# A change to a kernel

A Trainium2 kernel in Tile for eight cores. Each change is traced through the code before it is run; then its result is given, and at the end why.

## The inputs

From the reference program:

~~~python
kernel_name = 'mk_perceiver_d1_seqx_r2_55089e'
~~~

The reference program's inputs, by name, type and shape, before any split over the cores:

~~~text
x: bfloat16 [1, 512, 512]
ctx_1024: bfloat16 [1, 8192, 512]
L0_xattn_Wq: bfloat16 [512, 512]
L0_xattn_bq: bfloat16 [512]
L0_xattn_Wk: bfloat16 [512, 512]
L0_xattn_bk: bfloat16 [512]
L0_xattn_Wv: bfloat16 [512, 512]
L0_xattn_bv: bfloat16 [512]
L0_xattn_Wo: bfloat16 [512, 512]
L0_xattn_bo: bfloat16 [512]
L0_attn_W_qkv: bfloat16 [512, 1536]
L0_attn_qn_w: bfloat16 [512]
L0_attn_kn_w: bfloat16 [512]
L0_attn_W_out: bfloat16 [512, 512]
L0_attn_b_out: bfloat16 [512]
L0_ffn_Wr: bfloat16 [512, 8]
L0_ffn_router_bias: bfloat16 [8]
L0_ffn_Wg: bfloat16 [4, 512, 256]
L0_ffn_Wu: bfloat16 [4, 512, 256]
L0_ffn_Wd: bfloat16 [4, 256, 512]
L0_ffn_conv_w: bfloat16 [4, 1, 512]
L0_ffn_conv_b: bfloat16 [512]
~~~

## The kernel

This version passes the check below. Lines that stand in the diff are not repeated here, as marked.

~~~python
import math
import concourse.bass as bass
from concourse import mybir
from concourse.masks import make_identity
BF = mybir.dt.bfloat16
F32 = mybir.dt.float32
ALU = mybir.AluOpType
ACT = mybir.ActivationFunctionType
AX = mybir.AxisListType
ALL = ("core_a", "core_b", "hbm")
def input_shard_spec():
    return {
        "x": (None, ALL, None),
        "ctx_1024": (None, ALL, None),
        "L0_xattn_Wo": (ALL, None),
    }
def kernel(tc, ins, outs):
    nc = tc.nc
# ... lines 19 to 25 stand in the diff
        tc.psum_pool(name="ps", bufs=1) as pp,
    ):
        def big():
            return pp.tile([128, 2, 512], F32, name="big", tag="big", bufs=2)
        def med(shape, dt=F32):
            return pp.tile(shape, dt, name="med", tag="med", bufs=4)
        def W(shape, name, dt=BF):
            return wp.tile(shape, dt, name=name)
        def ld(eng, name, shape, src, dt=BF):
            t = W(shape, name, dt)
            eng.dma_start(out=t[:], in_=src)
            return t
        SP = nc.sync
        def after(dma, ins):
            tc.add_manual_dep(dma.ins, ins.ins.name,
                              mybir.DependencyInfo(mybir.DependencyClass.Sync, mybir.DependencyReason.DATA), reason="pace")
        xs = ld(SP, "xs", [64, 512], I["x"][0])
        wq = W([128, 4, 512], "wq")
        SP.dma_start(out=wq[:], in_=I["xattn_Wq"].rearrange("(p j) d -> p j d", j=4))
        bq = ld(S, "bq", [128, 4], I["xattn_bq"].rearrange("(p j) -> p j", j=4))
        wk = ld(SP, "wk", [128, 4, 512], I["xattn_Wk"].rearrange("(p j) d -> p j d", j=4))
        cx = W([128, 8, 512], "cx")
        csrc = I["ctx_1024"][0].rearrange("(p j) d -> p j d", j=8)
        SP.dma_start(out=cx[:, 0:4, :], in_=csrc[:, 0:4, :])
        SP.dma_start(out=cx[:, 4:8, :], in_=csrc[:, 4:8, :])
        wo = W([64, 512], "wo")
        bv = W([128, 4], "bv")
# ... lines 53 to 88 stand in the diff
        V.memset(zt[:], 0.0)
        ident = W([128, 128], "ident")
        make_identity(nc, ident[:])
        half = W([128, 2], "half", F32)
        V.memset(half[:, 0:1], -0.5)
        V.memset(half[:, 1:2], 0.5)
        hmask = W([128, 1, 4], "hmask")
        V.memset(hmask[:], 0.0)
        for h in range(4):
            V.memset(hmask[32 * h:32 * h + 32, :, h:h + 1], 1.0)
        ones = W([1, 64], "ones")
# ... lines 100 to 107 stand in the diff
        wvo = W([128, 8, 5, 64], "wvo")
# ... lines 109 to 146 stand in the diff
            replica_groups=[list(range(8))],
            shared_outs=[qall[:], wvo[:], kvr[:], halo[:, 1:9, :], yall[:]] + [m[:] for m in mlr] + [o[:] for o in orc],
            sems=13,
        ) as cc:
            sems = list(cc.sems)
            def bcast(dst, src, acq=None, **kw):
                s = sems.pop()
                inc = cc.remote_dma_broadcast_einops(dst, src, remote_sem=s, **kw)
# ... lines 155 to 168 stand in the diff
            sel = W([128, 16], "sel", F32)
            ps = med([128, 4, 64])
            for j in range(4):
                for c in range(4):
                    T.matmul(ps[:, j, :], lhsT=wqT[:, c, j, :], rhs=xnT[:, c, :], start=c == 0, stop=c == 3)
            qpT = W([128, 4, 64], "qpT")
            V.tensor_tensor(out=qpT[:], in0=ps[:], in1=bq[:].unsqueeze(2).to_broadcast([128, 4, 64]), op=ALU.add)
            ps = med([128, 4, 64])
            for c in range(4):
                for j in range(4):
                    T.matmul(ps[:, c, :], lhsT=wk[:, j, c * 128:(c + 1) * 128], rhs=qpT[:, j, :], start=j == 0, stop=j == 3)
            qsT = W([128, 4, 64], "qsT")
            S.mul(qsT[:], ps[:], 1.0 / math.sqrt(32.0))
            bcast(qall[:], qsT[:], repeat="R p c a -> S p c R a")
            cxT = W([128, 4, 8, 128], "cxT")
            for j2 in range(4):
                ps = med([128, 2, 4, 128], BF)
                for jj in range(2):
                    for c in range(4):
                        T.transpose(ps[:, jj, c, :], cx[:, 2 * j2 + jj, c * 128:(c + 1) * 128], ident[:])
                dst = cxT[:, :, 2 * j2:2 * j2 + 2, :].rearrange("p c j k -> p j c k")
                V.tensor_copy(dst[:, 0], ps[:, 0])
# ... lines 191 to 196 stand in the diff
                wosv = wo[:].rearrange("t (p c) -> t c p", c=4)
                for j in range(4):
# ... lines 199 to 204 stand in the diff
                for c in range(4):
                    for j in range(4):
                        T.matmul(ps[:, c, :], lhsT=wv[:, j, c * 128:(c + 1) * 128], rhs=woT[:, j, :], start=j == 0, stop=j == 3)
                for j in range(4):
                    T.matmul(ps[:, 4, :], lhsT=bv[:, j:j + 1].to_broadcast([128, 128]), rhs=woT[:, j, :], start=j == 0, stop=j == 3)
                wvs = W([128, 5, 64], "wvs")
                S.copy(wvs[:], ps[:])
# ... lines 212 to 220 stand in the diff
                for hf in range(2):
                    for c in range(4):
# ... lines 223 to 228 stand in the diff
                V.tensor_reduce(out=ml[:, 0:1], in_=sps[t][:].rearrange("p a b -> p (a b)"), axis=AX.X, op=ALU.max, negate=True)
            def expo(t):
                ml = mls[t]
                p = pbs[t] = kp.tile([128, 8, 128], BF, name="p")
                S.activation(out=p[:].rearrange("p a b -> p (a b)"), in_=sps[t][:].rearrange("p a b -> p (a b)"), func=ACT.Exp,
                             bias=ml[:, 0:1], accum_out=ml[:, 1:2])
                bcast(mlr[t][:], ml[:], repeat="R p f -> S p R f")
            def ptrans(t):
                pT = pts[t] = kp.tile([128, 8, 128], BF, name="pT")
                for hf in range(2):
                    tp = med([128, 4, 128], BF)
                    for j in range(4):
                        T.transpose(tp[:, j, :], pbs[t][:, 4 * hf + j, :], ident[:])
                    (S.copy if hf else V.tensor_copy)(pT[:, 4 * hf:4 * hf + 4, :], tp[:])
            def pv(t):
                po = med([128, 512])
                first = None
                for j in range(8):
                    i = T.matmul(po[:], lhsT=pts[t][:, j, :], rhs=cx[:, j, :], start=j == 0, stop=j == 7)
                    first = first or i
                return po, first
            def factor(t):
                ml = mls[t]
                nM = kp.tile([128, 1], F32, name="nM")
                V.tensor_reduce(out=nM[:], in_=mlr[t][:, :, 0], axis=AX.X, op=ALU.min)
                ew = kp.tile([128, 8], F32, name="ew")
                S.activation(out=ew[:], in_=mlr[t][:, :, 0], func=ACT.Exp, bias=nM[:], scale=-1.0)
                eo = kp.tile([128, 1], F32, name="eo")
                S.activation(out=eo[:], in_=ml[:, 0:1], func=ACT.Exp, bias=nM[:], scale=-1.0)
                el = kp.tile([128, 8], F32, name="el")
# ... lines 259 to 265 stand in the diff
                os_ = kp.tile([128, 512], BF, name="os")
                V.tensor_scalar(out=os_[:], in0=po[:], scalar1=f[:], scalar2=None, op0=ALU.mult)
                bcast(orc[t][:], os_[:], rearrange="R (S a) d -> S (R a) d")
            def merge(t):
                pm = med([128, 4, 16])
                for c in range(4):
                    T.matmul(pm[:, c, :], lhsT=orc[t][:, c * 128:(c + 1) * 128], rhs=selb[:], start=True, stop=True)
# ... lines 273 to 410 stand in the diff
            nT = W([128, 4, 64], "nT", F32)
            S.copy(nT[:], nps[:])
            rps = med([128, 4, 64])
            for g in range(4):
# ... lines 415 to 442 stand in the diff
                S.activation(out=th[:], in_=ps[:].rearrange("p e a t -> p (e a t)"), func=ACT.Tanh, scale=0.5)
                return th
            def silu2(th, ps):
                g = kp.tile([128, 256], BF, name="gs")
                V.scalar_tensor_tensor(out=g[:], in0=th[:], scalar=1.0, in1=ps[:].rearrange("p e a t -> p (e a t)"), op0=ALU.add, op1=ALU.mult)
                return g
            S.activation(out=sc[:, 0:8], in_=rp[:], func=ACT.Exp, scale=-1.0)
# ... lines 450 to 492 stand in the diff
                V.tensor_tensor(out=hid[:, 2 * eh:2 * eh + 2].rearrange("p e a t -> p (e a t)"), in0=gs[:],
                                in1=uc[:].rearrange("p e a t -> p (e a t)"), op=ALU.mult)
            finish_hid(0, gs0, u0p)
            gs1 = silu2(th1, g1p)
# ... lines 497 to 508 stand in the diff
~~~

## The check

Each version is built for the chip and then run in the instruction-level simulator with its race detector on. The run must end, and the outputs must be finite and agree with the reference within bounds. A version can fail by a data race, a semaphore race, a deadlock, NaN or inf, wrong values, a read of memory that it has not written, or a refusal by the build. The simulator fills memory that was never written with NaN and refuses most reads of bytes that still belong to an earlier tile. Tile gives a tile its slot at its first write; tiles of one tag take their slots in the order in which the code first writes them, while other ready work may be reordered; a deadlock over slots is found when the kernel is built. The race detector takes semaphore waits and drains, with what follows from them, as order. Queue order serves between TensorE's matmuls and transposes, except in the row-tile case below; on another engine it does not order a compute instruction's write after an earlier compute instruction's read, whatever the distance. It also counts as data races, when nothing orders them, two engines on one PSUM bank and 32-partition quadrant, reads included; two matmuls from different row tiles of one tiling mode into one bank and quadrant; and two Pool instructions in which different Q7 cores both read or both write the same 16 partitions, the cores being counted from each operand's start partition. A wait on an engine's compute instruction covers its earlier compute instructions. Most reads of SBUF or PSUM bytes last written under another tensor's name are refused, padding included.

## Change 1, to the kernel above

~~~diff
--- before.py
+++ after.py
@@ -19,7 +19,7 @@
     V, S, G, T = nc.vector, nc.scalar, nc.gpsimd, nc.tensor
     out = outs[0][0]
     I = {k.replace("L0_", ""): (v[:] if len(v.shape) < 3 else v) for k, v in ins.items()}
-    pid = nc.vector.partition_id()
+    pid = nc.gpsimd.partition_id()
     with (
         tc.sbuf_pool(name="w", bufs=1) as wp,
         tc.sbuf_pool(name="work", bufs=2) as kp,
@@ -53,36 +53,38 @@
         rows = W([1, 3, 512], "rows")
         wv = W([128, 4, 512], "wv")
         wqkv = W([128, 4, 1536], "wqkv")
-        qnw = W([64, 512], "qnw")
-        knw = W([64, 512], "knw")
+        qnw = W([128, 256], "qnw")
+        knw = W([128, 256], "knw")
         wout = W([128, 4, 512], "wout")
         wr = W([128, 4, 8], "wr")
-        rb = W([64, 8], "rb")
+        rb = W([128, 8], "rb")
         wg = W([128, 4, 4, 256], "wg")
         wu = W([128, 4, 4, 256], "wu")
         wd = W([128, 4, 2, 512], "wd")
-        cw = W([128, 4, 4], "cw")
-        qkvs = I["attn_W_qkv"].rearrange("(p c) n -> p c n", c=4)
+        cwr = W([16, 128], "cwr")
+        cw = W([128, 16], "cw")
+        qkvs = I["attn_W_qkv"].rearrange("(c p) n -> p c n", c=4)
         def l_wv(on):
             after(SP.dma_start(out=wv[:], in_=I["xattn_Wv"].rearrange("(p j) d -> p j d", j=4)), on)
             SP.dma_start(out=wo[:], in_=I["xattn_Wo"])
             SP.dma_start(out=bv[:], in_=I["xattn_bv"].rearrange("(p j) -> p j", j=4))
-            SP.dma_start(out=cw[:], in_=I["ffn_conv_w"][:, 0, :].rearrange("k (p c) -> p k c", c=4))
+            SP.dma_start(out=cwr[:], in_=I["ffn_conv_w"][:, 0, :].rearrange("k (c p) -> (k c) p", c=4))
         def l_qkv(i, on):
             after(SP.dma_start(out=wqkv[:, :, 512 * i:512 * i + 512], in_=qkvs[:, :, 512 * i:512 * i + 512]), on)
         def l_small(on):
             after(SP.dma_start(out=rows[:, 0, :], in_=I["xattn_bo"].partition_broadcast(1)), on)
-            SP.dma_start(out=knw[:], in_=I["attn_kn_w"].partition_broadcast(64))
-            SP.dma_start(out=qnw[:], in_=I["attn_qn_w"].partition_broadcast(64))
+            for hf in range(2):
+                SP.dma_start(out=knw[64 * hf:64 * hf + 64], in_=I["attn_kn_w"][256 * hf:256 * hf + 256].partition_broadcast(64))
+                SP.dma_start(out=qnw[64 * hf:64 * hf + 64], in_=I["attn_qn_w"][256 * hf:256 * hf + 256].partition_broadcast(64))
         def l_small2(on):
             after(SP.dma_start(out=rows[:, 1, :], in_=I["attn_b_out"].partition_broadcast(1)), on)
-            SP.dma_start(out=wr[:], in_=I["ffn_Wr"].rearrange("(p c) n -> p c n", c=4))
-            SP.dma_start(out=rb[:], in_=I["ffn_router_bias"].partition_broadcast(64))
+            SP.dma_start(out=wr[:], in_=I["ffn_Wr"].rearrange("(c p) n -> p c n", c=4))
+            SP.dma_start(out=rb[:], in_=I["ffn_router_bias"].partition_broadcast(128))
             SP.dma_start(out=rows[:, 2, :], in_=I["ffn_conv_b"].partition_broadcast(1))
         def l_wout(on):
             after(SP.dma_start(out=wout[:], in_=I["attn_W_out"].rearrange("(c p) n -> p c n", c=4)), on)
         def l_gu(t, n, h, on):
-            after(SP.dma_start(out=t[:, 2 * h:2 * h + 2], in_=I[n][2 * h:2 * h + 2].rearrange("e (p c) i -> p e c i", c=4)), on)
+            after(SP.dma_start(out=t[:, 2 * h:2 * h + 2], in_=I[n][2 * h:2 * h + 2].rearrange("e (c p) i -> p e c i", c=4)), on)
         def l_wd(h, on):
             after(SP.dma_start(out=wd[:, 2 * h:2 * h + 2], in_=I["ffn_Wd"][2 * h:2 * h + 2].rearrange("e (p a) n -> p e a n", a=2)), on)
         zt = W([128, 512], "zt")
@@ -100,8 +102,15 @@
         V.memset(ones[:], 1.0)
         halo = W([128, 9, 12], "halo")
         V.memset(halo[:], 0.0)
-        sc = W([64, 9], "sc", F32)
-        sb = W([64, 9], "sb", F32)
+        onesf = W([1, 128], "onesf", F32)
+        V.memset(onesf[:], 1.0)
+        epsr = W([1, 2], "epsr", F32)
+        V.memset(epsr[:, 0:1], 0.0)
+        V.memset(epsr[:, 1:2], 1e-5)
+        id2 = W([128, 64], "id2")
+        pair = W([128, 2, 64], "pair", F32)
+        sc = W([128, 9], "sc", F32)
+        sb = W([128, 9], "sb", F32)
         V.memset(sc[:, 8:9], 1e-9)
         V.memset(sb[:, 8:9], 3.0e38)
         qall = W([128, 4, 8, 64], "qall")
@@ -109,38 +118,57 @@
         mlr = [W([128, 8, 2], f"mlr{t}", F32) for t in range(4)]
         orc = [W([128, 512], f"orc{t}") for t in range(4)]
         kvr = W([128, 8, 132], "kvr")
-        yall = W([64, 8, 512], "yall")
+        yall = W([128, 8, 256], "yall")
         def warm(dst, n):
             for _ in range(n):
                 T.matmul(dst, lhsT=zt[:, 0:128], rhs=zt[:], start=True, stop=True, skip_group_check=True)
-        def power(t, up):
-            r = kp.tile([64, 1], F32, name="pw", bufs=6)
-            G.tensor_tensor(out=r[:], in0=t, in1=half[0:64, up:up + 1], op=ALU.pow)
+        def power(t, up, n=128):
+            r = kp.tile([n, 1], F32, name="pw", bufs=6)
+            G.tensor_tensor(out=r[:], in0=t, in1=half[0:n, up:up + 1], op=ALU.pow)
             return r
-        def stats(src):
+        def layernorm_x(src, name):
             st = kp.tile([64, 6], F32, name="ln_st")
             V.bn_stats(out=st[:], in_=src)
             mv = kp.tile([64, 2], F32, name="ln_mv")
             V.bn_aggr(out=mv[:], in_=st[:])
             ve = kp.tile([64, 1], F32, name="ln_ve")
             V.tensor_scalar(out=ve[:], in0=mv[:, 1:2], scalar1=1e-5, scalar2=None, op0=ALU.add)
-            return mv, ve
-        def layernorm(src, name):
-            mv, ve = stats(src)
-            r = power(ve[:], 0)
+            r = power(ve[:], 0, 64)
             h = W([64, 512], name)
             V.tensor_scalar(out=h[:], in0=src, scalar1=mv[:, 0:1], scalar2=r[:], op0=ALU.subtract, op1=ALU.mult)
             return h
-        def transp64(src, name, strided, relu=False):
+        def stats(src):
+            st = kp.tile([128, 6], F32, name="st")
+            V.bn_stats(out=st[:], in_=src)
+            mv = kp.tile([128, 2], F32, name="mv")
+            V.bn_aggr(out=mv[:], in_=st[:])
+            V.scalar_tensor_tensor(out=mv[:, 1:2], in0=mv[:, 0:1], scalar=mv[:, 0:1], in1=mv[:, 1:2], op0=ALU.mult, op1=ALU.add)
+            me = med([128, 2])
+            T.matmul(me[:], lhsT=onesf[:], rhs=epsr[:], start=True, stop=False)
+            T.matmul(me[:], lhsT=pair[:].rearrange("p a b -> p (a b)"), rhs=mv[:], start=False, stop=True)
+            mean = kp.tile([128, 2], F32, name="mean")
+            V.tensor_copy(mean[:], me[:])
+            ve = kp.tile([128, 1], F32, name="ve")
+            V.scalar_tensor_tensor(out=ve[:], in0=mean[:, 0:1], scalar=mean[:, 0:1], in1=mean[:, 1:2], op0=ALU.mult,
+                                   op1=ALU.subtract, reverse1=True)
+            return mean, ve
+        def transp64(src, name):
             ps = med([128, 4, 64], BF)
-            sv = src[:].rearrange("t (p c) -> t c p", c=4) if strided else src[:].rearrange("t (c p) -> t c p", c=4)
             for c in range(4):
-                T.transpose(ps[:, c, :], sv[:, c, :], ident[0:64, 0:64])
+                T.transpose(ps[:, c, :], src[:, c * 128:(c + 1) * 128], ident[0:64, 0:64])
             r = W([128, 4, 64], name)
+            V.tensor_copy(r[:], ps[:])
+            return r
+        def transp(src, name, relu=False):
+            ps = med([128, 2, 128], BF)
+            for j in range(2):
+                T.transpose(ps[:, j, :], src[:, j * 128:(j + 1) * 128], ident[:])
+            r = W([128, 2, 2, 64], name)
+            rv = r[:].rearrange("p j h t -> p j (h t)")
             if relu:
-                V.tensor_scalar(out=r[:], in0=ps[:], scalar1=0.0, scalar2=None, op0=ALU.max)
+                V.tensor_scalar(out=rv, in0=ps[:], scalar1=0.0, scalar2=None, op0=ALU.max)
             else:
-                V.tensor_copy(r[:], ps[:])
+                V.tensor_copy(rv, ps[:])
             return r
         ET = mybir.EngineType
         with tc.manual_schedule(engines={ET.PE, ET.Pool, ET.SP, ET.DVE, ET.Activation}), tc.collective(
@@ -155,14 +183,14 @@
                 cc.wait_inc(s, inc, acquire=[acq if acq is not None else dst])
             wb = big()
             warm(wb[:, 0, :], 9)
-            xn = layernorm(xs[:], "xn")
+            xn = layernorm_x(xs[:], "xn")
             wqT = W([128, 4, 4, 128], "wqT")
             def wq_t(j):
                 ps = med([128, 4, 128], BF)
                 for c in range(4):
                     T.transpose(ps[:, c, :], wq[:, j, c * 128:(c + 1) * 128], ident[:])
                 (V.tensor_copy if j % 2 else S.copy)(wqT[:, :, j, :], ps[:])
-            xnT = transp64(xn, "xnT", False)
+            xnT = transp64(xn, "xnT")
             for j in range(4):
                 wq_t(j)
             selb = W([128, 16], "selb")
@@ -191,6 +219,9 @@
                 S.copy(dst[:, 1], ps[:, 1])
             V.tensor_reduce(out=sel[:], in_=ident[:].rearrange("p (r a) -> p a r", a=16), axis=AX.X, op=ALU.add)
             V.tensor_copy(selb[:], sel[:])
+            V.tensor_tensor(out=id2[:], in0=ident[:, 0:64], in1=ident[:, 64:128], op=ALU.add)
+            for hf in range(2):
+                V.tensor_scalar(out=pair[:, hf, :], in0=id2[:], scalar1=0.5, scalar2=None, op0=ALU.mult)
             dg = W([128, 4, 4, 128], "dg")
             def wvo_pre():
                 ps = med([128, 4, 64], BF)
@@ -199,6 +230,9 @@
                     T.transpose(ps[:, j, :], wosv[:, j, :], ident[0:64, 0:64])
                 woT = W([128, 4, 64], "woT")
                 S.copy(woT[:], ps[:])
+                ps = med([128, 16], BF)
+                T.transpose(ps[:], cwr[:], ident[0:16, 0:16])
+                S.copy(cw[:], ps[:])
                 return woT
             def wvo_mm(woT):
                 ps = med([128, 5, 64])
@@ -212,9 +246,9 @@
                 bcast(wvo[:], wvs[:], repeat="R p c a -> S p R c a")
             def dg_pre(k):
                 for c in range(4):
-                    V.tensor_scalar(out=dg[:, k, c, :], in0=ident[:], scalar1=cw[:, k, c:c + 1], scalar2=None, op0=ALU.mult)
+                    V.tensor_scalar(out=dg[:, k, c, :], in0=ident[:], scalar1=cw[:, 4 * k + c:4 * k + c + 1], scalar2=None, op0=ALU.mult)
             oT = W([128, 4, 64], "oT")
-            sps, mls, pbs, pts, tps = {}, {}, {}, {}, {}
+            sps, mls, pbs, pts, sc_last = {}, {}, {}, {}, {}
             def score(t):
                 sp = sps[t] = big()
                 first = None
@@ -223,6 +257,7 @@
                         i = T.matmul(sp[:, hf, :], lhsT=qall[:, c].rearrange("p r a -> p (r a)")[:, t::4],
                                      rhs=cxT[:, c, 4 * hf:4 * hf + 4, :], start=c == 0, stop=c == 3)
                         first = first or i
+                sc_last[0] = i
                 return first
             def rowmax(t):
                 ml = mls[t] = kp.tile([128, 2], F32, name="ml", bufs=4)
@@ -259,7 +294,7 @@
                 L = kp.tile([128, 1], F32, name="L")
                 V.scalar_tensor_tensor(out=el[:], in0=ew[:], scalar=1.0, in1=mlr[t][:, :, 1], op0=ALU.mult, op1=ALU.mult, accum_out=L[:])
                 V.reciprocal(out=L[:], in_=L[:])
-                f = kp.tile([128, 1], F32, name="f")
+                f = kp.tile([128, 1], F32, name="f", bufs=3)
                 V.tensor_tensor(out=f[:], in0=eo[:], in1=L[:], op=ALU.mult)
                 return f
             def oscale(t, po, f):
@@ -273,138 +308,151 @@
                 S.copy(oT[:, :, t::4], pm[:])
             i = score(0)
             l_wv(i)
+            l_qkv(1, sc_last[0])
             rowmax(0)
             expo(0)
             i = score(1)
             l_small(i)
-            l_qkv(1, i)
+            l_qkv(2, sc_last[0])
             rowmax(1)
             ptrans(0)
             expo(1)
             woT = wvo_pre()
             i = score(2)
-            l_qkv(2, i)
+            l_qkv(0, sc_last[0])
             rowmax(2)
             expo(2)
             f = factor(0)
             po, i = pv(0)
-            l_qkv(0, i)
+            l_wout(i)
             ptrans(1)
             oscale(0, po, f)
             wvo_mm(woT)
             i = score(3)
-            l_wout(i)
-            l_small2(i)
+            l_gu(wg, "ffn_Wg", 0, i)
             rowmax(3)
             expo(3)
             f = factor(1)
             po, i = pv(1)
-            l_gu(wg, "ffn_Wg", 0, i)
+            l_small2(i)
+            l_gu(wu, "ffn_Wu", 0, i)
             ptrans(2)
             oscale(1, po, f)
             dg_pre(0)
             ptrans(3)
             f = factor(2)
             po, i = pv(2)
-            l_gu(wu, "ffn_Wu", 0, i)
             l_gu(wg, "ffn_Wg", 1, i)
+            f3 = factor(3)
             oscale(2, po, f)
-            dg_pre(1)
-            f = factor(3)
             merge(0)
             po, i = pv(3)
-            l_gu(wu, "ffn_Wu", 1, i)
-            oscale(3, po, f)
+            oscale(3, po, f3)
+            dg_pre(1)
             dg_pre(2)
             dg_pre(3)
-            R = big()[0:64, 0, :]
+            R = big()[:, 0, 0:256]
             Dm = big()[:, 0, :]
-            def acc(lhsT, rhs, start=False, dst=None):
-                return T.matmul(R if dst is None else dst, lhsT=lhsT, rhs=rhs, start=start, stop=True, skip_group_check=True)
-            acc(ident[0:64, 0:64], xs[:], True)
-            acc(ones[:], rows[:, 0, :])
-            acc(ones[:], wvo[0:1, :, 4, :])
+            def accs(lhsT, rhs, start=False):
+                for hf in range(2):
+                    i = T.matmul(R[64 * hf:64 * hf + 64], lhsT=lhsT, rhs=rhs(hf), start=start, stop=True, skip_group_check=True)
+                return i
+            def halves(t):
+                return lambda hf: t[:, 256 * hf:256 * hf + 256]
+            accs(ident[0:64, 0:64], halves(xs[:]), True)
+            accs(ones[:], halves(rows[:, 0, :]))
+            accs(ones[:], lambda hf: wvo[0:1, 4 * hf:4 * hf + 4, 4, :])
             merge(1)
+            warm(Dm, 4)
             merge(2)
-            warm(Dm, 4)
+            warm(Dm, 2)
             merge(3)
             for c in range(4):
-                i = acc(oT[:, c, :], wvo[:, :, c, :])
-            warm(Dm, 10)
+                i = accs(oT[:, c, :], lambda hf: wvo[:, 4 * hf:4 * hf + 4, c, :])
+            warm(Dm, 3)
+            l_gu(wu, "ffn_Wu", 1, i)
             l_wd(0, i)
             l_wd(1, i)
-            mv, ve = stats(R)
+            mean, ve = stats(R)
+            warm(Dm, 2)
             r = power(ve[:], 0)
-            xc = W([64, 512], "xc")
-            V.tensor_scalar(out=xc[:], in0=R, scalar1=mv[:, 0:1], scalar2=None, op0=ALU.subtract)
-            h1T = transp64(xc, "h1T", True)
-            r2 = kp.tile([64, 1], F32, name="r2")
-            V.scalar_tensor_tensor(out=r2[:], in0=r[:], scalar=1.0 / 512, in1=r[:], op0=ALU.mult, op1=ALU.mult)
-            ir = kp.tile([64, 1], F32, name="ir")
+            xc = W([128, 256], "xc")
+            V.tensor_scalar(out=xc[:], in0=R, scalar1=mean[:, 0:1], scalar2=None, op0=ALU.subtract)
+            h1T = transp(xc, "h1T")
+            r2 = kp.tile([128, 1], F32, name="r2")
+            V.scalar_tensor_tensor(out=r2[:], in0=r[:], scalar=2.0 / 512, in1=r[:], op0=ALU.mult, op1=ALU.mult)
+            ir = kp.tile([128, 1], F32, name="ir")
             V.tensor_tensor(out=ir[:], in0=ve[:], in1=r[:], op=ALU.mult)
             def proj(i):
-                ps = med([64, 512])
-                for c in range(4):
-                    T.matmul(ps[:], lhsT=h1T[:, c, :], rhs=wqkv[:, c, 512 * i:512 * i + 512], start=c == 0, stop=c == 3)
+                ps = med([128, 256])
+                for c in range(4):
+                    for hf in range(2):
+                        T.matmul(ps[64 * hf:64 * hf + 64], lhsT=h1T[:, c % 2, c // 2, :],
+                                 rhs=wqkv[:, c, 512 * i + 256 * hf:512 * i + 256 * hf + 256], start=c == 0, stop=c == 3,
+                                 skip_group_check=True)
                 return ps
             def sumsq(ps):
-                junk = kp.tile([64, 512], BF, name="junk")
-                ss = kp.tile([64, 1], F32, name="ss")
+                junk = kp.tile([128, 256], BF, name="junk")
+                ss = kp.tile([128, 1], F32, name="ss")
                 S.activation(out=junk[:], in_=ps[:], func=ACT.Square, accum_out=ss[:])
                 return ss
             def msq(ss):
-                t = kp.tile([64, 1], F32, name="msq")
-                V.tensor_scalar(out=t[:], in0=ss[:], scalar1=r2[:], scalar2=1e-6, op0=ALU.mult, op1=ALU.add)
+                ps = med([128, 1])
+                T.matmul(ps[:], lhsT=pair[:].rearrange("p a b -> p (a b)"), rhs=ss[:], start=True, stop=True)
+                t = kp.tile([128, 1], F32, name="msq")
+                V.tensor_scalar(out=t[:], in0=ps[:], scalar1=r2[:], scalar2=1e-6, op0=ALU.mult, op1=ALU.add)
                 return t
             kps = proj(1)
             ss = sumsq(kps)
-            kw = W([64, 512], "kw")
+            kw = W([128, 256], "kw")
             V.tensor_tensor(out=kw[:], in0=kps[:], in1=knw[:], op=ALU.mult)
-            pk = power(msq(ss)[:], 0)
-            k2 = W([64, 512], "k2")
+            k2 = W([128, 256], "k2")
             V.tensor_scalar(out=k2[:], in0=kw[:], scalar1=0.0, scalar2=None, op0=ALU.max)
             vps = proj(2)
+            pk = power(msq(ss)[:], 0)
             qps = proj(0)
-            s2 = kp.tile([64, 1], F32, name="s2")
+            s2 = kp.tile([128, 1], F32, name="s2")
             V.scalar_tensor_tensor(out=s2[:], in0=pk[:], scalar=r[:], in1=r[:], op0=ALU.mult, op1=ALU.mult)
-            vaug = W([64, 16, 33], "vaug")
-            V.tensor_scalar(out=vaug[:, :, 32:33], in0=r[:].unsqueeze(2).to_broadcast([64, 16, 1]), scalar1=pk[:], scalar2=None, op0=ALU.mult)
-            vv = vps[:].rearrange("t (h e) -> t h e", e=32)
-            S.mul(vaug[:, :, 0:32], vv, s2[:])
+            vaug = W([128, 8, 33], "vaug")
+            V.tensor_scalar(out=vaug[:, :, 32:33], in0=r[:].unsqueeze(2).to_broadcast([128, 8, 1]), scalar1=pk[:], scalar2=None, op0=ALU.mult)
+            S.mul(vaug[:, :, 0:32], vps[:].rearrange("t (h e) -> t h e", e=32), s2[:])
+            q2 = W([128, 256], "q2")
+            V.tensor_tensor(out=q2[:], in0=qps[:], in1=qnw[:], op=ALU.mult)
             ssq = sumsq(qps)
+            warm(Dm, 1)
             kvp = med([128, 4, 33])
-            for g in range(4):
-                for h in range(4):
-                    T.matmul(kvp[32 * h:32 * h + 32, g, :], lhsT=k2[:, (4 * g + h) * 32:(4 * g + h) * 32 + 32],
-                             rhs=vaug[:, 4 * g + h, :], start=True, stop=True, skip_group_check=True)
+            for g2 in range(2):
+                for a in range(4):
+                    for hf in range(2):
+                        h = 4 * g2 + a
+                        T.matmul(kvp[32 * a:32 * a + 32, 2 * hf + g2, :], lhsT=k2[64 * hf:64 * hf + 64, 32 * h:32 * h + 32],
+                                 rhs=vaug[64 * hf:64 * hf + 64, h, :], start=True, stop=True, skip_group_check=True)
             kvs = W([128, 132], "kvs")
             V.tensor_copy(kvs[:], kvp[:].rearrange("p a b -> p (a b)"))
             bcast(kvr[:], kvs[:], repeat="R p f -> S p R f")
-            q2 = W([64, 512], "q2")
-            V.tensor_tensor(out=q2[:], in0=qps[:], in1=qnw[:], op=ALU.mult)
+            qT = transp(q2, "qT", relu=True)
             pq = power(msq(ssq)[:], 1)
-            qT = transp64(q2, "qT", False, relu=True)
-            eq = kp.tile([64, 1], F32, name="eq")
+            eq = kp.tile([128, 1], F32, name="eq")
             V.scalar_tensor_tensor(out=eq[:], in0=pq[:], scalar=1e-6, in1=ir[:], op0=ALU.mult, op1=ALU.mult)
-            acc(ones[:], rows[:, 1, :])
-            warm(Dm, 5)
+            accs(ones[:], halves(rows[:, 1, :]))
+            warm(Dm, 3)
             kvp = med([128, 4, 33])
-            for s in range(8):
-                T.matmul(kvp[:].rearrange("p a b -> p (a b)"), lhsT=ident[:], rhs=kvr[:, s, :], start=s == 0, stop=s == 7)
+            for k in range(8):
+                T.matmul(kvp[:].rearrange("p a b -> p (a b)"), lhsT=ident[:], rhs=kvr[:, k, :], start=k == 0, stop=k == 7)
             ksb = W([128, 4, 4], "ksb")
             V.tensor_tensor(out=ksb[:], in0=kvp[:, :, 32:33].to_broadcast([128, 4, 4]), in1=hmask[:].to_broadcast([128, 4, 4]), op=ALU.mult)
             kvt = W([128, 4, 32], "kvt")
             S.copy(kvt[:], kvp[:, :, 0:32])
             dps = med([64, 16])
             for g in range(4):
-                T.matmul(dps[:, 4 * g:4 * g + 4], lhsT=qT[:, g, :], rhs=ksb[:, g, :], start=True, stop=True)
+                T.matmul(dps[:, 4 * g:4 * g + 4], lhsT=qT[:, g % 2, g // 2, :], rhs=ksb[:, g, :], start=True, stop=True)
             nps = med([128, 4, 64])
             for g in range(4):
                 for h in range(4):
                     T.matmul(nps[32 * h:32 * h + 32, g, :], lhsT=kvt[32 * h:32 * h + 32, g, :],
-                             rhs=qT[32 * h:32 * h + 32, g, :], start=True, stop=True, skip_group_check=True)
+                             rhs=qT[32 * h:32 * h + 32, g % 2, g // 2, :], start=True, stop=True, skip_group_check=True)
             den = kp.tile([64, 16], F32, name="den")
-            V.tensor_scalar(out=den[:], in0=dps[:], scalar1=eq[:], scalar2=None, op0=ALU.add)
+            V.tensor_scalar(out=den[:], in0=dps[:], scalar1=eq[0:64], scalar2=None, op0=ALU.add)
             rden = kp.tile([64, 16], BF, name="rden")
             with nc.allow_low_precision("normaliser multiplies a bf16 product"):
                 V.reciprocal(out=rden[:], in_=den[:])
@@ -415,28 +463,37 @@
                 for h in range(4):
                     T.matmul(rps[32 * h:32 * h + 32, g, :], lhsT=rden[:, 4 * g + h:4 * g + h + 1].to_broadcast([64, 32]),
                              rhs=ident[0:64, 0:64], start=True, stop=True, skip_group_check=True)
+            warm(Dm, 1)
             ooT = W([128, 4, 64], "ooT")
             V.tensor_tensor(out=ooT[:], in0=nT[:], in1=rps[:], op=ALU.mult)
             for c in range(4):
-                acc(ooT[:, c, :], wout[:, c, :])
-            warm(Dm, 11)
-            h2 = layernorm(R, "h2")
-            h2T = transp64(h2, "h2T", True)
+                accs(ooT[:, c, :], lambda hf: wout[:, c, 256 * hf:256 * hf + 256])
+            warm(Dm, 3)
+            mean, ve = stats(R)
+            warm(Dm, 4)
+            r = power(ve[:], 0)
+            h2 = W([128, 256], "h2")
+            V.tensor_scalar(out=h2[:], in0=R, scalar1=mean[:, 0:1], scalar2=r[:], op0=ALU.subtract, op1=ALU.mult)
+            h2T = transp(h2, "h2T")
             hs = W([128, 4, 3], "hs")
-            G.tensor_copy(hs[:], h2T[:, :, 61:64])
+            h2v = h2T[:].rearrange("p j h t -> p (j h) t")
+            G.tensor_copy(hs[:], h2v[:, :, 61:64])
             bcast(halo[:, 1:9, :], hs[:].rearrange("p c a -> p (c a)"), repeat="R p f -> S p R f")
             hcv = W([128, 4, 67], "hcv")
-            G.tensor_copy(hcv[:, :, 3:67], h2T[:])
-            rp = med([64, 8])
+            G.tensor_copy(hcv[:, :, 3:67], h2v)
+            G.tensor_copy(hcv[:, :, 0:3], halo[:, bass.ds(pid, 1), :].rearrange("p o (c a) -> p (o c) a", a=3))
+            def h2c(c):
+                return h2T[:, c % 2, c // 2, :]
+            rp = med([128, 8])
             for c in range(4):
-                T.matmul(rp[:], lhsT=h2T[:, c, :], rhs=wr[:, c, :], start=c == 0, stop=c == 3)
+                for hf in range(2):
+                    T.matmul(rp[64 * hf:64 * hf + 64], lhsT=h2c(c), rhs=wr[:, c, :], start=c == 0, stop=c == 3, skip_group_check=True)
             def gate(w, eh):
                 ps = med([128, 2, 2, 64])
                 for e in range(2):
                     for a in range(2):
                         for c in range(4):
-                            T.matmul(ps[:, e, a, :], lhsT=w[:, 2 * eh + e, c, a::2], rhs=h2T[:, c, :],
-                                     start=c == 0, stop=c == 3)
+                            T.matmul(ps[:, e, a, :], lhsT=w[:, 2 * eh + e, c, a::2], rhs=h2c(c), start=c == 0, stop=c == 3)
                 return ps
             def tanh(ps):
                 th = kp.tile([128, 256], F32, name="th")
@@ -450,43 +507,43 @@
             V.tensor_scalar(out=sc[:, 0:8], in0=sc[:, 0:8], scalar1=1.0, scalar2=None, op0=ALU.add)
             V.reciprocal(out=sc[:, 0:8], in_=sc[:, 0:8])
             V.tensor_tensor(out=sb[:, 0:8], in0=sc[:, 0:8], in1=rb[:], op=ALU.add)
-            mx = kp.tile([64, 8], F32, name="mx")
+            mx = kp.tile([128, 8], F32, name="mx")
             V.max(out=mx[:], in_=sb[:, 0:8])
             g0p = gate(wg, 0)
             th0 = tanh(g0p)
             u0p = gate(wu, 0)
-            wm = kp.tile([64, 9], F32, name="wm")
-            sm = kp.tile([64, 1], F32, name="sm")
+            wm = kp.tile([128, 9], F32, name="wm")
+            sm = kp.tile([128, 1], F32, name="sm")
             V.scalar_tensor_tensor(out=wm[:], in0=sb[:], scalar=mx[:, 1:2], in1=sc[:], op0=ALU.is_ge, op1=ALU.mult, accum_out=sm[:])
             V.reciprocal(out=sm[:], in_=sm[:])
-            cwh = W([64, 4], "cwh")
+            cwh = W([128, 4], "cwh")
             V.tensor_scalar(out=cwh[:], in0=wm[:, 0:4], scalar1=sm[:], scalar2=0.5, op0=ALU.mult, op1=ALU.mult)
             gs0 = silu2(th0, g0p)
-            Rv = R.rearrange("t (p c) -> t c p", c=4)
             def conv(k):
                 for c in range(4):
-                    acc(hcv[:, c, k:k + 64], dg[:, k, c, :], dst=Rv[:, c, :])
-            acc(ones[:], rows[:, 2, :])
+                    hf, j = c // 2, c % 2
+                    T.matmul(R[64 * hf:64 * hf + 64, 128 * j:128 * j + 128], lhsT=hcv[:, 2 * j + hf, k:k + 64], rhs=dg[:, k, c, :],
+                             start=False, stop=True, skip_group_check=True)
+            accs(ones[:], halves(rows[:, 2, :]))
             conv(3)
             cps = med([128, 4, 1, 64])
             for e in range(4):
-                T.matmul(cps[:, e, 0, :], lhsT=cwh[:, e:e + 1].to_broadcast([64, 128]), rhs=ident[0:64, 0:64], start=True, stop=True)
+                T.matmul(cps[:, e, 0, :], lhsT=cwh[0:64, e:e + 1].to_broadcast([64, 128]), rhs=ident[0:64, 0:64], start=True, stop=True)
             cwb = W([128, 4, 1, 64], "cwb", F32)
             S.copy(cwb[:], cps[:])
             g1p = gate(wg, 1)
             th1 = tanh(g1p)
             u1p = gate(wu, 1)
             hid = W([128, 4, 2, 64], "hid")
-            cwt = W([64, 8], "cwt", F32)
+            cwt = W([128, 8], "cwt", F32)
             V.tensor_scalar(out=cwt[:], in0=wm[:, 0:8], scalar1=sm[:], scalar2=None, op0=ALU.mult)
-            V.tensor_copy(hcv[:, :, 0:3], halo[:, bass.ds(pid, 1), :].rearrange("p o (c a) -> p (o c) a", a=3))
-            c46 = kp.tile([64, 1], F32, name="c46")
+            c46 = kp.tile([128, 1], F32, name="c46")
             V.tensor_tensor(out=c46[:], in0=cwt[:, 4:5], in1=cwt[:, 6:7], op=ALU.add)
-            hr = W([64, 512], "hr")
+            hr = W([128, 256], "hr")
             V.tensor_scalar(out=hr[:], in0=h2[:], scalar1=0.0, scalar2=None, op0=ALU.max)
-            dgi = W([64, 2, 64], "dgi")
-            V.tensor_scalar(out=dgi[:, 0], in0=ident[0:64, 0:64], scalar1=c46[:], scalar2=None, op0=ALU.mult)
-            V.tensor_scalar(out=dgi[:, 1], in0=ident[0:64, 0:64], scalar1=cwt[:, 7:8], scalar2=None, op0=ALU.mult)
+            dgi = W([128, 2, 64], "dgi")
+            S.mul(dgi[:, 0], id2[:], c46[:])
+            S.mul(dgi[:, 1], id2[:], cwt[:, 7:8])
             def finish_hid(eh, gs, ups):
                 uc = kp.tile([128, 2, 2, 64], BF, name="uc")
                 V.tensor_tensor(out=uc[:], in0=ups[:], in1=cwb[:, 2 * eh:2 * eh + 2].to_broadcast([128, 2, 2, 64]), op=ALU.mult)
@@ -497,12 +554,15 @@
             finish_hid(1, gs1, u1p)
             for k in range(3):
                 conv(k)
-            acc(dgi[:, 0], h2[:])
-            acc(dgi[:, 1], hr[:])
+            for hf in range(2):
+                for i, t in enumerate((h2, hr)):
+                    T.matmul(R[64 * hf:64 * hf + 64], lhsT=dgi[64 * hf:64 * hf + 64, i, :], rhs=t[64 * hf:64 * hf + 64, :],
+                             start=False, stop=True, skip_group_check=True)
             for e in range(4):
                 for a in range(2):
-                    acc(hid[:, e, a, :], wd[:, e, a, :])
-            y = W([64, 512], "y")
+                    accs(hid[:, e, a, :], lambda hf: wd[:, e, a, 256 * hf:256 * hf + 256])
+            y = W([128, 256], "y")
             V.tensor_copy(y[:], R)
-            bcast(yall[:], y[:], repeat="R t d -> S t R d")
-        nc.sync.dma_start(out=out.rearrange("(r t) d -> t r d", r=8), in_=yall[:])
+            bcast(yall[:], y[:], repeat="R p f -> S p R f")
+        for hf in range(2):
+            nc.sync.dma_start(out=out.rearrange("(r t) d -> t r d", r=8)[:, :, 256 * hf:256 * hf + 256], in_=yall[64 * hf:64 * hf + 64])
~~~

### Trace

1. Hunks in order.
- `partition_id` moves from Vector to Pool.
- `qnw`, `knw`, `rb` get 128 partitions; `cwr` [16,128] is new and `cw` becomes [128,16]; several weights are loaded `(c p)` instead of `(p c)`.
- New `onesf`, `epsr`, `id2`, `pair`; `sc`, `sb` get 128 partitions; `yall` becomes [128,8,256].
- `stats` becomes a cross-half average through a `med` PSUM tile; `transp` works on [128,256].
- `wvo_pre` gains a transpose of `cwr`; `dg_pre` indexes `4 * k + c`.
- `sc_last` and the load pacing change; `f` gets `bufs=3`; `factor(3)` moves earlier.
- `R` becomes [128,256] in one bank; projections, `kvp`, `rp`, conv and the tail write it or their tiles in two 64-partition halves.
- The halo copy moves from Vector to Pool; the output leaves in two DMAs.

2. Does the folded layout keep its indices? Partition 64*hf+t, column d means token t, channel 256*hf+d. `transp` puts channel 256*hf+128*j+p at `r[p, j, hf, t]`, so chunk c = 2*hf+j is read as `[c % 2, c // 2]`. For c=0: (0,0); c=1: (1,0); c=3: (1,1). `wqkv`, `wr`, `wg` and `wu` are loaded `(c p)`, which agrees. In conv, `h2v` is `(j h)`, read as `2 * j + hf`; its target `R[64*hf.., 128*j..]` is channel chunk 2*hf+j = c, and `dg[:, k, c, :]` uses `cw[:, 4k+c]` from `(k c) p`. Indices agree.

3. Are the statistics right? `pair[p, m]` is 0.5 where p and m agree modulo 64. `mv[:,1]` becomes mean²+var, the average of halves plus `epsr` (0, 1e-5) gives mean and E[x²]+eps. `reverse1=True` turns the subtraction into in1 minus mean², as its name says. For `msq`, the 0.5 is offset by `scalar=2.0 / 512`. `onesf`, `epsr`, `id2` and `pair` are all written before `stats`. The two matmuls into `me` have K=1 and K=128, with `start=True` only on the first. Values hold.

4. Zero regions in `R`: the first `accs` has `start=True` for both halves. hf=0 writes quadrants 0 and 1, hf=1 writes 2 and 3. The Trainium skill's PSUM page limits the clearing to the bank on the quadrants written, so the second start does not clear the first half's bits. The same covers `proj` and `rp`.

5. Can slots of `med` deadlock? From `kps`: slot 0 `kps`, 1 `vps`, 2 the `msq` tile, 3 `qps`, then `kvp` reuses 0 (readers `sumsq` and `kw`, both earlier), `qT`'s tile reuses 2 (released before 1, since the `vaug` multiply needs what is computed from the `msq` tile), the second `msq` reuses 1 (reader the `vaug` multiply, earlier in code), the second `kvp` reuses 3 (readers `q2`, `ssq`, earlier). No reader is queued behind its own replacement.

6. Pool: `power` with n=128 or 64, and the copies into `hcv`, all start at partition 0, so a core serves the same partitions in each. `hcv[:, :, 0:3]` and `hcv[:, :, 3:67]` do not overlap, and no operand is in PSUM. `halo` is acquired by the broadcast's wait. Nothing there fails.

7. Now matmuls whose contraction starts at partition 64, which are new. In the `kvp` loop: `lhsT=k2[64 * hf:64 * hf + 64, 32 * h:32 * h + 32]`, `rhs=vaug[64 * hf:64 * hf + 64, h, :]`, output `kvp[32 * a:32 * a + 32, 2 * hf + g2, :]`.
- First trip, g2=0, a=0, hf=0: rows 0-63, output partitions 0-31, columns 0-32.
- Second trip, hf=1: rows 64-127, output partitions 0-31, columns 66-98.
- Middle, g2=1, a=0: hf=0 to columns 33-65 from rows 0-63; hf=1 to columns 99-131 from rows 64-127, both in quadrant 0.
- Last, g2=1, a=3: both in quadrant 3.
`kvp` is [128,4,33] fp32, 528 bytes per partition, hence one bank.

8. Does something order the pair hf=0, hf=1? Both have K=64 and M=32, so one tiling mode; the row tiles begin at 0 and 64. They are adjacent on TensorE, with no instruction on another engine between them whose result the second needs: `k2` and `vaug` are both complete before the first. Disjoint columns do not help: the PSUM page says different row tiles may not access one bank at the same time, that software must synchronise them, and that two such writes into one bank and quadrant raise the collision at four or more columns. Here there are 33 columns. The language's own bank tracking gives two TensorE instructions queue order only, which is not enough across row tiles. In the old loop every `k2` operand was on rows 0-63, so the case did not arise. This is a conflict on each of eight pairs.

9. The other partial-row matmuls. `dgi[64 * hf:64 * hf + 64, i, :]` goes to `R[64 * hf:...]`: row tile 0 to quadrants 0-1, row tile 64 to quadrants 2-3, so no shared quadrant between the two. The early K=64 `accs(ident[0:64, 0:64], ...)` into quadrants 2-3 came from row tile 0, but reads of `R` by `stats`, on which later matmuls depend, lie between. `nps` pairs row tile h with quadrant h. Only `kvp` fails.

10. Build legality. `S.mul(dgi[:, 0], id2[:], c46[:])` has a [128,1] scale like `s2`. Vector inputs start in one quadrant. The `cwr` transpose is [16,128] to [128,16] with a 16 by 16 identity. `factor(3)` ahead of `oscale(2)` adds one live `f`, met by `bufs=3`. No refusal is visible.

11. Weighing: layout, statistics, slots and operands hold on the printed lines. The `kvp` pairs conflict on every schedule, since they are adjacent and unordered. The forecast is a data race of the PSUM bank kind, at the hf=1 matmul of the first `kvp` loop.

Verdict before the run: it fails with a data race (chance of passing: 6 in 100).

### Result

The version failed with a data race.

~~~text
concourse.bass_interp.WorkerRaceCondition: Worker process crashed during simulation: 1 (exit code 1), 2 (exit code 1), 3 (exit code 1), 4 (exit code 1), 5 (exit code 1), 6 (exit code 1), 7 (exit code 1), 8 (exit code 1)
Worker 1 raised bass_rust.PsumBankConflict: PSUM bank conflict (core 0): PE WRITE(med_738) and the earlier PE WRITE(med_738) both use PSUM bank 6, partitions 0-31, and nothing orders them: the earlier instruction is PE instruction #569 and engine PE is only synchronized with PE instructions through #549. PSUM collision: two Tensor Engine matmuls from different row tiles (stationary operands at SBUF partitions 0 and 64, tiling mode 64x32) write the same PSUM bank quadrant (partitions 0-31 and 0-31) without ordering. The PE array runs different row tiles of one tiling mode concurrently; on trn2  [cut]
Prior Instruction I-739 :  PE Matmult wait:S[Activation_88]>=32 out=[dt.float32@med_738_set:[[132, 32], [1, 33]]] in=[dt.bfloat16@vaug_729_set:[[264, 64], [1, 33]], dt.bfloat16@k2_701_set:[[256, 64], [1, 32]]] start_tensor_calc=True stop_tensor_calc=True tile_size=(64, 32) tile_position=(0, 0) ldweights=False  layer=timed_kernel
Current Instruction I-740 :  PE Matmult out=[dt.float32@med_738_set+66:[[132, 32], [1, 33]]] in=[dt.bfloat16@vaug_729_set+16896:[[264, 64], [1, 33]], dt.bfloat16@k2_701_set+16384:[[256, 64], [1, 32]]] start_tensor_calc=True stop_tensor_calc=True tile_size=(64, 32) tile_position=(64, 0) ldweights=False  layer=timed_kernel
Prior Instruction Traceback:
File "kernel.py", line 428, in kernel
T.matmul(kvp[32 * a:32 * a + 32, 2 * hf + g2, :], lhsT=k2[64 * hf:64 * hf + 64, 32 * h:32 * h + 32],
~~~

## Trying a fix

Step 8 of the trace found this: I-739 and I-740 are its first pair, row tiles 0 and 64 in mode 64x32, both into `med_738`, bank 6, partitions 0-31. Giving each `hf` its own PSUM tile, hence its own bank, removes the sharing for all eight pairs.

~~~diff
--- before.py
+++ after.py
@@ -421,13 +421,14 @@
             ssq = sumsq(qps)
             warm(Dm, 1)
-            kvp = med([128, 4, 33])
+            kvh = [med([128, 2, 33]) for _ in range(2)]
             for g2 in range(2):
                 for a in range(4):
                     for hf in range(2):
                         h = 4 * g2 + a
-                        T.matmul(kvp[32 * a:32 * a + 32, 2 * hf + g2, :], lhsT=k2[64 * hf:64 * hf + 64, 32 * h:32 * h + 32],
+                        T.matmul(kvh[hf][32 * a:32 * a + 32, g2, :], lhsT=k2[64 * hf:64 * hf + 64, 32 * h:32 * h + 32],
                                  rhs=vaug[64 * hf:64 * hf + 64, h, :], start=True, stop=True, skip_group_check=True)
             kvs = W([128, 132], "kvs")
-            V.tensor_copy(kvs[:], kvp[:].rearrange("p a b -> p (a b)"))
+            for hf in range(2):
+                V.tensor_copy(kvs[:, 66 * hf:66 * hf + 66], kvh[hf][:].rearrange("p a b -> p (a b)"))
             bcast(kvr[:], kvs[:], repeat="R p f -> S p R f")
             qT = transp(q2, "qT", relu=True)
~~~

Each bank now sees one row tile, and columns 66*hf+33*g2 keep the old order in `kvs`. The extra `med` tile takes the slot of the first `msq`, whose reader is earlier; the `qT` tile then takes that of `vps`, the second `msq` that of `qps`, all read before. Four slots still suffice, and PSUM does not grow. What remains is a fault in the later, unrun half of the change; none shows in the printed lines. Chance of passing: 85 in 100.

The patched version passed the check.

The run confirms the repair in the simulator, not on a chip, and with it the forecast that four `med` slots suffice. The patch cures the fault: the two row tiles write separate banks, and the matmuls keep their order and may still overlap. It costs one more `med` tile, and the one copy into `kvs` becomes two. The printed lines show no other place to mend.

## Why change 1 failed

The deciding rule is on the Trainium skill's PSUM page: two TensorE writes from different row tiles of one tiling mode into one bank and quadrant need synchronisation by software. Before the change every `k2` operand lay on partitions 0-63, so all these matmuls shared one row tile and queue order sufficed. A chip would be harmed too: the page records error 1004 from four fp32 columns per matmul.

The trace in hindsight. Steps 7 and 8 decided it, with the right cause, on printed lines: the columns, the 528 bytes and the eight pairs recount correctly.

Step 1 is false in saying that `kvp` is written "in two 64-partition halves"; its outputs are 32-partition blocks, and only its operands are halves. Step 7 is false in calling contractions that start at partition 64 "new": `kvt[32 * h:32 * h + 32, g, :]` at h=2 already starts there, safely, since each row tile h writes only quadrant h.

The pass of the patched version supports step 9's "Only `kvp` fails" and, in the simulator, the closures of steps 2 to 4, 6 and 10, since it keeps those lines. It does not keep step 5's slot order, because it adds a `med` tile; that closure rests on the failing version itself, which was built and reached the simulator, while a deadlock over slots is found at the build.

To carry over. When a change folds data so that matmuls contract over partitions 0-63 and 64-127 in turn, check that outputs from different row tiles of one tiling mode never meet in one PSUM bank and quadrant without a wait or an explicit drain between them; disjoint columns and TensorE queue order do not separate them.
